# A change to a kernel

A Trainium2 kernel in raw Bass. Each change is traced through the code before it is run; then its result is given, and at the end why.

## The inputs

From the reference program:

~~~python
kernel_name = 'mk_conv_seq_d2_conv_nhwc384_r4_8acd6d'
~~~

The reference program's inputs, by name, type and shape:

~~~text
x: float32 [16, 16, 16, 96]
L0_conv_n1_g: float32 [96]
L0_conv_n1_b: float32 [96]
L0_conv_w_in: float32 [96, 192]
L0_conv_b_in: float32 [192]
L0_conv_k_conv: float32 [3, 3, 1, 192]
L0_conv_on_g: float32 [192]
L0_conv_on_b: float32 [192]
L0_conv_w_out: float32 [192, 96]
L0_conv_b_out: float32 [96]
L0_conv_n2_g: float32 [96]
L0_conv_n2_b: float32 [96]
L0_conv_w1: float32 [96, 384]
L0_conv_b1: float32 [384]
L0_conv_w2: float32 [384, 96]
L0_conv_b2: float32 [96]
L1_conv_norm1_scale: float32 [96]
L1_conv_norm1_bias: float32 [96]
L1_conv_Wu: float32 [96, 96]
L1_conv_bu: float32 [96]
L1_conv_Wg: float32 [96, 96]
L1_conv_bg: float32 [96]
L1_conv_A: float32 [96, 96]
L1_conv_norm2_scale: float32 [96]
L1_conv_norm2_bias: float32 [96]
L1_conv_mlp_w1: float32 [96, 384]
L1_conv_mlp_b1: float32 [384]
L1_conv_mlp_w2: float32 [384, 96]
L1_conv_mlp_b2: float32 [96]
~~~

## The kernel

This version passes the check below. Parts that the changes do not touch are left out, as marked.

~~~python
from contextlib import ExitStack
import concourse.bass as bass
from concourse import mybir
F32 = mybir.dt.float32
F32R = mybir.dt.float32r
ALU = mybir.AluOpType
ACT = mybir.ActivationFunctionType
IMAGES, SIDE, D = 16, 16, 96
INNER, HIDDEN, STEPS = 2 * D, 4 * D, 8
DECAY, GAIN = 0.6, 0.4
P = 128
TOKENS = SIDE * SIDE
TILES = IMAGES // 2
TILE = 2 * TOKENS
CHUNKS = TILE // P
HB = INNER - P
HJ = HIDDEN // P
ROW = SIDE + 1
IMG = ROW * ROW
LEAD = ROW + 1
TAPS = [(dy, dx) for dy in (-1, 0, 1) for dx in (-1, 0, 1)]
EPS0, EPS1 = 1e-5, 1e-6
QS = 2 * STEPS - 1
SEEDS = 2 * (STEPS - 1)
T_BANK = 0
V_BANK = 6
M1_BANK = (V_BANK, 7, 1)
REC_BANK = (4, 2, 5, 3)
PREP_WIN = 3
PREP_WOUT = 7
PREP_BIAS0 = 12
PREP_BROW = 13
PREP_WOC = 16
PREP_W1 = 19
PREP_WUT = 22
PREP_BU = 23
PREP_BG = 24
PREP_ALL = PREP_BG + HJ
COLS = (["n1_g", "n1_b", "b_inA", "b_inB"] + [f"kA{t}" for t in range(9)] + [f"kB{t}" for t in range(9)]
# ... lines 40 to 44 left out
def tile_known(t):
    return not isinstance(t, int) or 0 <= t < TILES
def peeled(i, k):
    return isinstance(i, int) and i == k
def is_last(t):
    return peeled(t, TILES - 1)
def wait(engine, sem, count):
    if not isinstance(count, int) or count > 0:
        engine.wait_ge(sem, count)
def build(nc, x, cols_d, rows_d, w0_d, w1_d, mix_d, ident_d, out):
    x_d = x.rearrange("(t i p) f -> t p i f", i=2, p=P)
    out_d = out.rearrange("(t i p) f -> t p i f", i=2, p=P)
    with ExitStack() as ctx:
        def sb(name, cols, dt=F32, rows=P):
            return ctx.enter_context(nc.sbuf_tensor(name, [rows, cols], dt))
        def sem(name):
            return ctx.enter_context(nc.semaphore(name))
        bank = [ctx.enter_context(nc.psum_tensor(f"bank{b}", [P, 512], F32)) for b in range(8)]
# ... lines 63 to 76 left out
        woA, woB0, woB1 = sb("woA", D), sb("woB0", D), sb("woB1", D)
        a_i, a_half, wuT, wuai = sb("a_i", D), sb("a_half", D), sb("wuT", D), sb("wuai", D)
        bias = sb("bias", 16)
        brow = sb("brow", D)
        B = {n: bias[:, k:k + 1] for k, n in enumerate(
            ["inA", "inB", "b1_0", "b1_1", "b1_2", "m1_0", "m1_1", "m1_2", "u", "g", "u_neg_half", "g_half",
             "v_half"])}
        def col(name, n=P):
            k = COLS.index(name)
            return cols[0:n, k:k + 1]
        x_all = sb("x_all", TILES * CHUNKS * D)
        st1, mv1, rs1, ng1 = sb("st1", 24), sb("mv1", 8), sb("rs1", 4), sb("ng1", 4)
        st2, mv2, rs2, ng2 = sb("st2", 24), sb("mv2", 8), sb("rs2", 4), sb("ng2", 4)
        stm, mvm, rsm = sb("stm", 24), sb("mvm", 8), sb("rsm", 4)
        st3, mv3, rs3 = sb("st3", 24), sb("mv3", 8), sb("rs3", 4)
        st4, mv4, rs4 = sb("st4", 24), sb("mv4", 8), sb("rs4", 4)
        power, minus, eps0, eps1 = (sb(n, 4) for n in ("power", "minus", "eps0", "eps1"))
        xn1, xn2, xn3, xn4 = (sb(f"xn{k}", CHUNKS * D) for k in (1, 2, 3, 4))
        xc1, xc2, xc3, xc4 = (sb(f"xc{k}", TILE) for k in (1, 2, 3, 4))
        xh1, xh2, xh3, xh4 = (sb(f"xh{k}", TILE, F32R) for k in (1, 2, 3, 4))
        xl1, xl2, xl3, xl4 = (sb(f"xl{k}", TILE, F32R) for k in (1, 2, 3, 4))
        SPAN_A, SPAN_B = LEAD + 2 * IMG + LEAD, LEAD + IMG + LEAD
        pA, pB = sb("pA", SPAN_A), sb("pB", SPAN_B)
        cA, cB = sb("cA", (2 * SIDE + 1) * SIDE), sb("cB", TOKENS)
        local = sb("local", 2 * 2 * INNER)
        mixed = sb("mixed", 2 * 2 * INNER)
        mcA, mcB = sb("mcA", TILE), sb("mcB", TOKENS)
        xb, x2 = sb("xb", CHUNKS * D), sb("x2", CHUNKS * D)
        hid = sb("hid", HJ * TILE)
        th, nu, vh, q, h8 = (sb(n, TILE) for n in ("th", "nu", "vh", "q", "h8"))
        x4, x4b, y = sb("x4", CHUNKS * D), sb("x4b", CHUNKS * D), sb("y", CHUNKS * D)
        hid1 = sb("hid1", HJ * TILE)
        s = {n: sem(n) for n in (
            "cols_loaded", "ident_loaded", "rows_loaded", "w0_loaded", "w0_rest_loaded", "mix_loaded",
            "w1_loaded", "ones_set", "pads_zero", "prep", "prep_psum", "prep_high", "prep_low",
            "x_loaded", "bn1_step", "mv1_ready", "ln1_step", "xn1_ready", "trx_done", "x1_split", "x1_lo",
            "p_psum", "p_ready", "tap0_done", "conv_step", "cT_done", "local_ready", "mix_done", "mixed_ready",
            "bnm_step", "mvm_ready", "lnm_step", "mtr_done", "mc_ready", "wout_done", "xb_ready", "x2_ready",
            "bn2_step", "mv2_ready", "ln2_step", "xn2_ready", "x2b_ready", "tr2_done", "x2_split", "x2_lo",
            "hid_psum", "gelu_done", "w2_done", "x3_ready",
            "bn3_step", "mv3_ready", "ln3_step", "xn3_ready", "tr3_done", "x3_split", "x3_lo", "ugv_psum",
            "ugv_ready", "bits_set", "seeded", "step_done", "q_ready", "h8_ready", "trh_done", "x4_ready",
# ... lines 119 to 121 left out
        def x_tile(t):
            return x_all[:, bass.ts(t, CHUNKS * D)]
        def half(h):
            return slice(h * TOKENS, (h + 1) * TOKENS)
        def rec(k, h):
            return bank[REC_BANK[2 * h + k % 2]][0:D, 0:TOKENS]
        def run(engine, body0, body1, turn, head=lambda i: None):
            for i in range(-2, 3):
                body0(i)
            with engine.Fori(3, TILES - 2) as i:
                body0(i)
            for i in range(TILES - 2, TILES + 1):
                body0(i)
                head(i)
            turn()
            body1(1)
            body1(2)
            with engine.Fori(3, TILES - 2) as i:
                body1(i)
            for i in range(TILES - 2, TILES + 2):
                body1(i)
        def vgu_bank(t):
            return (2, 3, T_BANK) if peeled(t, 0) else M1_BANK
        def tap_views(k):
            dy, dx = TAPS[k]
            at = LEAD + dy * ROW + dx
            shifted = (pA[:, at:at + (2 * SIDE + 1) * ROW], pB[:, at:at + SIDE * ROW])
            return [(acc[:, :].rearrange("c (r w) -> c r w", w=SIDE),
                     src.rearrange("c (r w) -> c r w", w=ROW)[:, :, 0:SIDE])
                    for acc, src in zip((cA, cB), shifted)]
        @block.sync
        def _(sp):
            sp.dma_start(x_tile(0).rearrange("p (i f) -> p i f", i=2), x_d[0]).then_inc(s["x_loaded"], 16)
            sp.dma_start(w0[:, 0:W0_EARLY], w0_d[:, 0:W0_EARLY]).then_inc(s["w0_loaded"], 16)
            sp.dma_start(w0[:, W0_EARLY:], w0_d[:, W0_EARLY:]).then_inc(s["w0_rest_loaded"], 16)
            def load_x(t):
                sp.wait_ge(s["x_loaded"], 16 * t)
                sp.dma_start(x_tile(t).rearrange("p (i f) -> p i f", i=2), x_d[t]).then_inc(s["x_loaded"], 16)
# ... lines 160 to 163 left out
            sp.dma_start(w1[:, :], w1_d).then_inc(s["w1_loaded"], 16)
            for t in range(3, TILES):
                load_x(t)
            with sp.Fori(0, TILES) as t:
                sp.wait_ge(s["y_ready"], t + 1)
                sp.dma_start(out_d[bass.ds(t, 1)].rearrange("t p i f -> (t p) i f"),
                             y[:, :].rearrange("p (i f) -> p i f", i=2)).then_inc(s["y_stored"], 16)
            sp.wait_ge(s["y_stored"], 16 * TILES)
        @block.gpsimd
        def _(pool):
# ... lines 174 to 178 left out
            pool.wait_ge(s["ones_set"], 5)
            def split_low(lo, v, hi):
                return pool.tensor_tensor(lo[0:D, :], v[0:D, :], hi[0:D, :].bitcast(F32), ALU.subtract)
            def inverse_std(rs, mv, eps, step, done):
                pool.tensor_tensor(rs[:, :], mv[:, 1:8:2], eps[:, :], ALU.add).then_inc(step, 1)
                pool.wait_ge(step, done + 1)
                pool.tensor_tensor(rs[:, :], rs[:, :], power[:, :], ALU.pow).then_inc(step, 1)
            def minus_mean(ng, mv, step):
                pool.tensor_tensor(ng[:, :], mv[:, 0:8:2], minus[:, :], ALU.mult).then_inc(step, 1)
            def normalize(xn, v, ng, rs, ready):
                for k in range(CHUNKS):
                    pool.tensor_scalar(xn[:, k * D:(k + 1) * D], v[:, k * D:(k + 1) * D], ng[:, k:k + 1],
                                       rs[:, k:k + 1], ALU.add, ALU.mult).then_inc(ready, 1)
            def add_row(res, v, row, ready):
                pool.tensor_tensor(res.rearrange("p (k c) -> p k c", c=D),
                                   v.rearrange("p (k c) -> p k c", c=D),
                                   row.unsqueeze(1).broadcast_to([P, CHUNKS, D]), ALU.add).then_inc(ready, 1)
            def setup2():
                for count, low, v, high in ((8, w3_l, w3_f, w3_h), (9, m1_l, m1_f, m1_h)):
                    pool.wait_ge(s["prep_high"], count)
                    pool.tensor_tensor(low[0:D, :], v[0:D, :], high[0:D, :].bitcast(F32), ALU.subtract)\
                        .then_inc(s["prep_low"], 1)
            def body0(i):
                n, f, c, m, g = i + 2, i + 1, i, i - 1, i - 2
                if tile_known(f):
                    pool.wait_ge(s["x1_split"], 2 * f + 2)
                    wait(pool, s["p_psum"], 2 * f)
                    split_low(xl1, xc1, xh1).then_inc(s["x1_lo"], 1)
                if tile_known(g):
                    add_row(x_tile(g), x2[:, :], rows[:, D:2 * D], s["x2b_ready"])
                if tile_known(n):
                    pool.wait_ge(s["mv1_ready"], 4 * n + 4)
                    wait(pool, s["xn1_ready"], 4 * n)
                    minus_mean(ng1, mv1, s["ln1_step"])
                    inverse_std(rs1, mv1, eps0, s["ln1_step"], 4 * n + 1)
                    pool.wait_ge(s["ln1_step"], 4 * n + 3)
                    pool.tensor_tensor(ng1[:, :], ng1[:, :], rs1[:, :], ALU.mult).then_inc(s["ln1_step"], 1)
                if tile_known(g):
                    pool.wait_ge(s["x2_split"], 2 * g + 2)
                    wait(pool, s["hid_psum"], 3 * g)
                    split_low(xl2, xc2, xh2).then_inc(s["x2_lo"], 1)
                if tile_known(m):
                    pool.wait_ge(s["mvm_ready"], 4 * m + 4)
                    inverse_std(rsm, mvm, eps0, s["lnm_step"], 2 * m)
                    if peeled(i, 1):
                        setup2()
                    pool.wait_ge(s["mv2_ready"], 4 * m + 4)
                    minus_mean(ng2, mv2, s["ln2_step"])
                    inverse_std(rs2, mv2, eps0, s["ln2_step"], 3 * m + 1)
                    wait(pool, s["tr2_done"], m)
                    pool.wait_ge(s["ln2_step"], 3 * m + 3)
                if tile_known(c):
                    pool.wait_ge(s["x_loaded"], 16 * c + 16)
                    if peeled(i, 0):
                        pool.wait_ge(s["prep"], PREP_BROW)
                    wait(pool, s["x2_ready"], 4 * c)
                    add_row(xb[:, :], x_tile(c), brow[:, :], s["xb_ready"])
                if tile_known(m):
                    normalize(xn2, x2, ng2, rs2, s["xn2_ready"])
            def ln3_std(n):
                if tile_known(n):
                    pool.wait_ge(s["mv3_ready"], 4 * n + 4)
                    wait(pool, s["xn3_ready"], 4 * n)
                    inverse_std(rs3, mv3, eps1, s["ln3_step"], 2 * n)
            def ln3_low(f):
                if tile_known(f):
                    pool.wait_ge(s["x3_split"], 2 * f + 2)
                    wait(pool, s["ugv_psum"], 3 * f)
                    split_low(xl3, xc3, xh3).then_inc(s["x3_lo"], 1)
            def head(i):
                if i == TILES - 2:
                    ln3_std(0)
                if i == TILES - 1:
                    ln3_low(0)
                    ln3_std(1)
            def turn():
                body0(TILES + 1)
                ln3_low(1)
                ln3_std(2)
            def body1(i):
                n, f, m = i + 2, i + 1, i - 1
                if tile_known(m):
                    pool.wait_ge(s["mv4_ready"], 4 * m + 4)
                    wait(pool, s["xn4_ready"], 4 * m)
                    inverse_std(rs4, mv4, eps1, s["ln4_step"], 2 * m)
                ln3_std(n)
                ln3_low(f)
                if tile_known(m):
                    wait(pool, s["y_ready"], m)
                    add_row(x4b[:, :], x4[:, :], rows[:, 2 * D:3 * D], s["x4b_ready"])
                if tile_known(m) and not is_last(m):
                    pool.wait_ge(s["x4_split"], 2 * m + 2)
                    wait(pool, s["hid1_psum"], 3 * m)
                    split_low(xl4, xc4, xh4).then_inc(s["x4_lo"], 1)
            run(pool, body0, body1, turn, head)
        @block.scalar
        def _(act):
            act.dma_start(cols[:, :], cols_d).then_inc(s["cols_loaded"], 16)
            act.dma_start(ident[:, :], ident_d).then_inc(s["ident_loaded"], 16)
            act.dma_start(rows[:, :], rows_d.broadcast_to([P, 3 * D])).then_inc(s["rows_loaded"], 16)
            def split_high(xc, xh, src, done):
                act.activation(xc, src, ACT.Copy).then_inc(done, 1)
                act.activation(xh, src, ACT.Copy).then_inc(done, 1)
            def setup2():
                act.wait_ge(s["prep"], PREP_BG)
                for name, source, scale in (("u_neg_half", "u", -0.5), ("g_half", "g", 0.5)):
                    act.activation(B[name][0:D], B[source][0:D], ACT.Copy, scale=scale)\
                       .then_inc(s["prep_high"], 1)
                act.wait_ge(s["w1_loaded"], 16)
# ... lines 288 to 290 left out
                act.activation(w3_f[0:D, 0:2 * D], w1[0:D, 0:2 * D], ACT.Copy, scale=col("s3", D))\
                   .then_inc(s["prep_high"], 1)
                act.activation(wuai[0:D, :], bank[7][0:D, P:P + D], ACT.Copy, scale=0.5)\
                   .then_inc(s["prep_high"], 1)
                act.activation(m1_f[0:D, :], w1[0:D, W1["m1"][0]:W1["m1"][1]], ACT.Copy, scale=col("s4", D))\
                   .then_inc(s["prep_high"], 1)
                act.wait_ge(s["prep_high"], 5)
                act.activation(w3_f[0:D, 2 * D:3 * D], wuai[0:D, :], ACT.Copy, scale=col("s3", D))\
                   .then_inc(s["prep_high"], 1)
                act.wait_ge(s["prep_high"], 7)
                act.activation(w3_h[0:D, :], w3_f[0:D, :], ACT.Copy).then_inc(s["prep_high"], 1)
                act.activation(m1_h[0:D, :], m1_f[0:D, :], ACT.Copy).then_inc(s["prep_high"], 1)
            def gelu0(g, banks):
                wait(act, s["w2_done"], g)
                for j in range(HJ):
                    act.wait_ge(s["hid_psum"], 3 * g + j + 1)
                    act.activation(hid[:, j * TILE:(j + 1) * TILE], bank[banks[j]][:, :], ACT.Gelu,
                                   bias=B[f"b1_{j}"]).then_inc(s["gelu_done"], 1)
            def split3(f):
                if tile_known(f):
                    act.wait_ge(s["tr3_done"], f + 1)
                    wait(act, s["x3_lo"], f)
                    wait(act, s["ugv_psum"], 3 * f)
                    split_high(xc3[0:D, :], xh3[0:D, :], bank[T_BANK][0:D, :], s["x3_split"])
            def normalize1(n):
                if not tile_known(n):
                    return
                act.wait_ge(s["ln1_step"], 4 * n + 4)
                act.wait_ge(s["x_loaded"], 16 * n + 16)
# ... lines 320 to 324 left out
            def padded_images(f):
                if not tile_known(f):
                    return
                act.wait_ge(s["p_psum"], 2 * f + 2)
                if peeled(f, 0):
                    act.wait_ge(s["pads_zero"], 4)
# ... lines 331 to 338 left out
                for grp, (acc, src) in enumerate(tap_views(0)):
                    wait(act, s["cT_done"], 2 * f + grp - 1)
                    act.wait_ge(s["p_ready"], 2 * f + 1 + grp)
                    act.activation(acc, src, ACT.Copy, scale=col(("kA0", "kB0")[grp]))\
                       .then_inc(s["tap0_done"], 1)
            def body0(i):
                n, f, m, g = i + 2, i + 1, i - 1, i - 2
                if tile_known(m):
                    for k in range(2):
                        if k == 0:
                            act.wait_ge(s["cT_done"], 2 * m + 2)
                            wait(act, s["mix_done"], 2 * m)
                        act.activation(local[:, k * 384:(k + 1) * 384], bank[4 + k][:, 0:384],
                                       ACT.Copy).then_inc(s["local_ready"], 1)
                if peeled(i, TILES):
                    split3(0)
                if tile_known(f):
                    act.wait_ge(s["trx_done"], f + 1)
                    wait(act, s["x1_lo"], f)
                    wait(act, s["p_psum"], 2 * f)
                    split_high(xc1[0:D, :].rearrange("c (i p a) -> c i a p", i=2, a=2),
                               xh1[0:D, :].rearrange("c (i p a) -> c i a p", i=2, a=2),
                               bank[0][0:D, :].rearrange("c (i a p) -> c i a p", i=2, a=2), s["x1_split"])
                if tile_known(m):
                    wait(act, s["mtr_done"], m)
                    wait(act, s["mvm_ready"], 4 * m)
                    for a in range(2):
                        act.wait_ge(s["mix_done"], 2 * m + a + 1)
                        act.activation(mixed[:, a * 384:(a + 1) * 384], bank[4 + a][:, 0:384],
                                       ACT.Copy).then_inc(s["mixed_ready"], 1)
                if tile_known(g):
                    act.wait_ge(s["tr2_done"], g + 1)
                    wait(act, s["x2_lo"], g)
                    wait(act, s["hid_psum"], 3 * g)
                    split_high(xc2[0:D, :], xh2[0:D, :], bank[1][0:D, :], s["x2_split"])
                if tile_known(m):
                    act.wait_ge(s["mtr_done"], m + 1)
                    wait(act, s["wout_done"], m)
                    act.activation(mcA[:, :], bank[4][:, :], ACT.Copy).then_inc(s["mc_ready"], 1)
                    act.activation(mcB[:, :], bank[5][:, 0:TOKENS], ACT.Copy).then_inc(s["mc_ready"], 1)
                first_w_in = peeled(i, -1)
                if first_w_in:
                    padded_images(f)
                else:
                    normalize1(n)
                if peeled(i, 1):
                    setup2()
                if peeled(i, TILES):
                    evac_ugv(0)
                    for k in range(2):
                        act.wait_ge(s["bits_set"], 2 * k + 2)
                        seed(0, k)
                if tile_known(g) and not is_last(g):
                    gelu0(g, (6, 7, 6))
                if not first_w_in:
                    padded_images(f)
                else:
                    normalize1(n)
# ... lines 397 to 411 left out
            def seed(c, k):
                if tile_known(c):
                    for h in range(2):
                        if k != 1:
                            wait(act, s["q_ready"], QS * c + (2 * k - 2 + h if k else h - 1))
                        act.activation(rec(k, h), vh[0:D, half(h)], ACT.Copy).then_inc(s["seeded"], 1)
            def turn():
                seed(0, 2)
                seed(0, 3)
                body0(TILES + 1)
                seed(0, 4)
                split3(1)
                seed(0, 5)
                seed(0, 6)
                gelu0(TILES - 1, M1_BANK)
                act.preload_act_table(ACT.Gelu_apprx_tanh)
            def body1(i):
                f, c, m, g = i + 1, i, i - 1, i - 2
                def gelu(j):
                    if tile_known(g):
                        if j == 0:
                            wait(act, s["m2_done"], g)
                        act.wait_ge(s["hid1_psum"], 3 * g + j + 1)
                        act.activation(hid1[:, j * TILE:(j + 1) * TILE], bank[M1_BANK[j]][:, :],
                                       ACT.Gelu_apprx_tanh, bias=B[f"m1_{j}"]).then_inc(s["gelu1_done"], 1)
                if tile_known(c):
                    evac_ugv(c)
                seed(c, 0)
                seed(c, 1)
                gelu(0)
                gelu(1)
                seed(c, 2)
                gelu(2)
                seed(c, 3)
                split3(f)
                seed(c, 4)
                seed(c, 5)
                seed(c, 6)
                if tile_known(m):
                    act.wait_ge(s["tr4_done"], m + 1)
                    wait(act, s["x4_lo"], m)
                    wait(act, s["hid1_psum"], 3 * m)
                    split_high(xc4[0:D, :], xh4[0:D, :], bank[T_BANK][0:D, :], s["x4_split"])
# ... lines 455 to 457 left out
        def _(dve):
            def stats(st, mv, chunk, step, ready, t, between):
                for k in range(CHUNKS):
                    dve.bn_stats(st[:, 6 * k:6 * k + 6], chunk(k)).then_inc(step, 1)
                between(0)
                dve.wait_ge(step, 4 * t + 4)
                between(1)
                for k in range(CHUNKS):
                    dve.bn_aggr(mv[:, 2 * k:2 * k + 2], st[:, 6 * k:6 * k + 6]).then_inc(ready, 1)
            count = [0]
            def prep(instruction):
                count[0] += 1
                instruction.then_inc(s["prep"], 1)
                return count[0]
            def split_weight(v, hi, lo, width, done):
                dve.wait_ge(s["prep"], done)
                high = prep(dve.tensor_copy(hi[0:D, 0:width], v[0:D, 0:width]))
                dve.wait_ge(s["prep"], high)
                return prep(dve.tensor_tensor(lo[0:D, 0:width], v[0:D, 0:width],
                                              hi[0:D, 0:width].bitcast(F32), ALU.subtract))
            def w0s(name, n=P):
                return w0[0:n, W0[name][0]:W0[name][1]]
            def w1s(name, n=P):
                return w1[0:n, W1[name][0]:W1[name][1]]
            def scaled(res, v, factor):
                return prep(dve.tensor_scalar(res, v, factor, None, ALU.mult, ALU.bypass))
            def setup_w_in():
                dve.wait_ge(s["cols_loaded"], 16)
                dve.wait_ge(s["w0_loaded"], 16)
                done = scaled(wi_f[0:D, :], w0s("w_in", D), col("n1_g", D))
                done = split_weight(wi_f, wi_h, wi_l, 384, done)
                assert done == PREP_WIN
# ... lines 490 to 515 left out
            def setup1():
                dve.wait_ge(s["w1_loaded"], 16)
                prep(dve.tensor_tensor(a_i[0:D, :], w1s("A", D), ident[0:D, 0:D], ALU.subtract))
                done = scaled(a_half[0:D, :], w1s("A", D), 0.5)
                dve.wait_ge(s["prep_psum"], 4)
                done = prep(dve.tensor_copy(wuT[0:D, :], bank[7][0:D, 0:D]))
                assert done == PREP_WUT
                dve.wait_ge(s["prep_psum"], 5)
                bu = prep(dve.tensor_tensor(B["u"][0:D], bank[6][0:D, 0:1], col("bu", D), ALU.add))
                assert bu == PREP_BU
                prep(dve.tensor_tensor(B["g"][0:D], bank[6][0:D, 1:2], col("bg", D), ALU.add))
                for j in range(HJ):
                    done = prep(dve.tensor_tensor(B[f"m1_{j}"], bank[6][:, 2 + j:3 + j], col(f"m1_{j}"),
                                                  ALU.add))
                assert done == PREP_ALL
            def residual3(e, psum):
                dve.wait_ge(s["x2b_ready"], e + 1)
                dve.wait_ge(s["w2_done"], e + 1)
                dve.tensor_tensor(x_tile(e), psum[:, 0:384], x_tile(e), ALU.add).then_inc(s["x3_ready"], 1)
            def normalize(xn, v, mv, rs, ready):
                for k in range(CHUNKS):
                    dve.tensor_scalar(xn[:, k * D:(k + 1) * D], v[:, k * D:(k + 1) * D],
                                      mv[:, 2 * k:2 * k + 1], rs[:, k:k + 1],
                                      ALU.subtract, ALU.mult).then_inc(ready, 1)
            def ln3_stats(n, between=lambda h: None):
                dve.wait_ge(s["x3_ready"], n + 1)
                wait(dve, s["ln3_step"], 2 * n)
                wait(dve, s["xn3_ready"], 4 * n)
                xt = x_tile(n)
                stats(st3, mv3, lambda k: xt[:, k * D:(k + 1) * D], s["bn3_step"], s["mv3_ready"], n, between)
            def ln3_normalize(n):
                if tile_known(n):
                    dve.wait_ge(s["ln3_step"], 2 * n + 2)
                    wait(dve, s["tr3_done"], n)
                    normalize(xn3, x_tile(n), mv3, rs3, s["xn3_ready"])
            def head(i):
                if i == TILES - 2:
                    ln3_stats(0)
                if i == TILES - 1:
                    ln3_normalize(0)
                    ln3_stats(1)
            def body0(i):
                n, c, m, e = i + 2, i, i - 1, i - 3
                def tap(k, groups=(0, 1)):
                    if not tile_known(c):
                        return
                    for grp in groups:
                        acc, src = tap_views(k)[grp]
                        if k == 1:
                            dve.wait_ge(s["tap0_done"], 2 * c + 1 + grp)
                        else:
                            dve.wait_ge(s["conv_step"], 16 * c + 2 * k - 3 + grp)
                        dve.scalar_tensor_tensor(out=acc, in0=src, scalar=col(f"k{'AB'[grp]}{k}"), in1=acc,
                                                 op0=ALU.mult, op1=ALU.add).then_inc(s["conv_step"], 1)
                if peeled(i, -1):
# ... lines 571 to 573 left out
                    wait(dve, s["ln1_step"], 4 * n)
                    xt = x_tile(n)
                    stats(st1, mv1, lambda k: xt[:, k * D:(k + 1) * D], s["bn1_step"], s["mv1_ready"], n,
                          between=lambda grp: tap(1, [grp]))
                else:
                    tap(1)
                if peeled(i, -1):
                    setup0()
                tap(2)
                tap(3)
                if tile_known(e):
                    residual3(e, bank[7])
                if peeled(i, 1):
                    setup1()
                tap(4)
                if tile_known(m):
                    dve.wait_ge(s["mixed_ready"], 2 * m + 2)
                    wait(dve, s["lnm_step"], 2 * m)
                    def chunk(k):
                        at = (k % 2) * 2 * INNER + (k // 2) * INNER
                        return mixed[:, at:at + INNER]
                    stats(stm, mvm, chunk, s["bnm_step"], s["mvm_ready"], m,
                          between=lambda grp: tap(5, [grp]))
                else:
                    tap(5)
                tap(6)
                tap(7)
                if peeled(i, TILES):
                    ln3_normalize(1)
                if tile_known(m):
                    dve.wait_ge(s["xb_ready"], m + 1)
                    dve.wait_ge(s["lnm_step"], 2 * m + 2)
                    wait(dve, s["xn2_ready"], 4 * m)
                    wait(dve, s["x2b_ready"], m)
                    dve.wait_ge(s["wout_done"], m + 1)
                    for k in range(CHUNKS):
                        dve.scalar_tensor_tensor(out=x2[:, k * D:(k + 1) * D], in0=bank[1][:, k * D:(k + 1) * D],
                                                 scalar=rsm[:, k:k + 1], in1=xb[:, k * D:(k + 1) * D],
# ... lines 612 to 619 left out
            def step(c, k, halves=(0, 1)):
                if tile_known(c):
                    for h in halves:
                        dve.wait_ge(s["step_done"], SEEDS * c + 2 * k + h + 1)
                        dve.scalar_tensor_tensor(out=q[0:D, half(h)], in0=th[0:D, half(h)], scalar=1.0,
                                                 in1=rec(k, h), op0=ALU.add, op1=ALU.mult)\
                           .then_inc(s["q_ready"], 1)
            def first_q(c):
                dve.wait_ge(s["ugv_ready"], 3 * c + 3)
                dve.scalar_tensor_tensor(out=q[0:D, :], in0=th[0:D, :], scalar=1.0, in1=nu[0:D, :],
                                         op0=ALU.add, op1=ALU.mult).then_inc(s["q_ready"], 1)
            def last_h(c):
                wait(dve, s["trh_done"], c)
                dve.wait_ge(s["q_ready"], QS * c + QS)
                dve.scalar_tensor_tensor(out=h8[0:D, :], in0=nu[0:D, :], scalar=-2.0, in1=q[0:D, :],
                                         op0=ALU.mult, op1=ALU.add).then_inc(s["h8_ready"], 1)
            def turn():
                first_q(0)
                for k in range(3):
                    step(0, k)
                residual3(TILES - 2, bank[7])
                step(0, 3)
                step(0, 4)
                ln3_stats(2, between=lambda h: step(0, 5, [h]))
                step(0, 6)
                last_h(0)
                residual3(TILES - 1, bank[T_BANK])
                ln3_normalize(2)
            def body1(i):
                n, c, m, g = i + 2, i, i - 1, i - 2
                if tile_known(c):
                    first_q(c)
                if tile_known(m):
                    dve.wait_ge(s["trh_done"], m + 1)
                    wait(dve, s["xn4_ready"], 4 * m)
                    wait(dve, s["x4b_ready"], m)
                    dve.tensor_tensor(x4[:, :], bank[T_BANK][:, 0:384], x_tile(m), ALU.add)\
                       .then_inc(s["x4_ready"], 1)
                    wait(dve, s["ln4_step"], 2 * m)
                    dve.wait_ge(s["x4_ready"], m + 1)
                    stats(st4, mv4, lambda k: x4[:, k * D:(k + 1) * D], s["bn4_step"], s["mv4_ready"], m,
                          between=lambda h: step(c, 0, [h]))
                else:
                    step(c, 0)
                step(c, 1)
                if tile_known(n):
                    ln3_stats(n, between=lambda h: step(c, 2, [h]))
                else:
                    step(c, 2)
                step(c, 3)
                if tile_known(m):
                    dve.wait_ge(s["ln4_step"], 2 * m + 2)
                    wait(dve, s["tr4_done"], m)
                    normalize(xn4, x4, mv4, rs4, s["xn4_ready"])
                step(c, 4)
                if is_last(m):
                    dve.wait_ge(s["x4_split"], 2 * m + 2)
                    dve.wait_ge(s["hid1_psum"], 3 * m)
                    dve.tensor_tensor(xl4[0:D, :], xc4[0:D, :], xh4[0:D, :].bitcast(F32), ALU.subtract)\
                       .then_inc(s["x4_lo"], 1)
                if tile_known(g):
                    dve.wait_ge(s["x4b_ready"], g + 1)
                    wait(dve, s["y_stored"], 16 * g)
                    dve.wait_ge(s["m2_done"], g + 1)
                    dve.tensor_tensor(y[:, :], bank[V_BANK][:, 0:384], x4b[:, :], ALU.add)\
                       .then_inc(s["y_ready"], 1)
                step(c, 5)
                ln3_normalize(n)
                step(c, 6)
                if tile_known(c):
                    last_h(c)
            run(dve, body0, body1, turn, head)
        @block.tensor
        def _(pe):
            def wc0(name, lo=0, hi=None, n=P):
                a, b = W0[name]
                return w0[0:n, a + lo:b if hi is None else a + hi]
            def wc1(name, lo=0, hi=None, n=P):
                a, b = W1[name]
                return w1[0:n, a + lo:b if hi is None else a + hi]
            def setup_bias():
                pe.wait_ge(s["cols_loaded"], 16)
                pe.wait_ge(s["w0_loaded"], 16)
                pe.matmul(bank[4][:, 0:1], wc0("w_in", 0, 128, D), col("n1_b", D), start=True, stop=True)
                pe.matmul(bank[4][:, 1:2], wc0("w_in", 128, 256, D), col("n1_b", D), start=True, stop=False)
                pe.matmul(bank[4][:, 1:2], wc0("w_in", 256, 384, D), col("n1_b", D), start=False, stop=True)
                pe.wait_ge(s["w0_rest_loaded"], 16)
                for j in range(HJ):
                    last = pe.matmul(bank[4][:, 2 + j:3 + j], wc0("w1", j * P, (j + 1) * P, D), col("n2_b", D),
                                     start=True, stop=True)
                last.then_inc(s["prep_psum"], 1)
            def setup_w_out():
                pe.wait_ge(s["prep"], PREP_WOUT)
                pe.matmul(bank[5][:, 0:D], onbA[:, :], wc0("w_outA"), start=True, stop=False)
                pe.matmul(bank[5][:, 0:D], onbB[0:HB, :], wc0("w_outB", n=HB), start=False, stop=True)\
                  .then_inc(s["prep_psum"], 1)
                pe.matmul(bank[6][:, 0:D], ones[:, :], woA_f[:, :], start=True, stop=False)
                pe.matmul(bank[6][:, 0:D], ones[0:HB, :], woB_f[0:HB, :], start=False, stop=True)\
                  .then_inc(s["prep_psum"], 1)
            def setup1():
                pe.wait_ge(s["w1_loaded"], 16)
                pe.transpose(bank[7][0:D, 0:D], wc1("Wu", n=D), ident[0:D, 0:D]).then_inc(s["prep_psum"], 1)
                pe.matmul(bank[6][0:D, 0:1], wc1("Wu", n=D), col("c3", D), start=True, stop=True)
                pe.matmul(bank[6][0:D, 1:2], wc1("Wg", n=D), col("c3", D), start=True, stop=True)
                for j in range(HJ):
                    last = pe.matmul(bank[6][:, 2 + j:3 + j], wc1("m1", j * P, (j + 1) * P, D), col("c4", D),
                                     start=True, stop=True)
                last.then_inc(s["prep_psum"], 1)
            def setup2():
                pe.wait_ge(s["prep"], PREP_BU)
                pe.matmul(bank[7][0:D, P:P + D], wuT[0:D, :], a_i[0:D, :], start=True, stop=True)
                pe.matmul(bank[7][0:D, 2 * P:2 * P + 1], a_i[0:D, :], B["u"][0:D], start=True, stop=True)\
                  .then_inc(s["prep_psum"], 1)
            def transposes(dst, src, done):
                for k in range(CHUNKS):
                    last = pe.transpose(dst[0:D, k * P:(k + 1) * P], src[:, k * D:(k + 1) * D], ident[:, :])
                last.then_inc(done, 1)
            def three_passes(dst, wh, wl, xh, xl, first=True, last=True):
                pe.matmul(dst, wh, xh, start=first, stop=False)
                pe.matmul(dst, wh, xl, start=False, stop=False)
                return pe.matmul(dst, wl, xh, start=False, stop=last)
            def mlp1(g, j, psum):
                if j == 0:
                    pe.wait_ge(s["x2_lo"], g + 1)
                    pe.wait_ge(s["x2_split"], 2 * g + 2)
                    wait(pe, s["gelu_done"], 3 * g)
                w = slice(P * j, P * (j + 1))
                three_passes(psum[:, :], w1_h[0:D, w], w1_l[0:D, w], xh2[0:D, :], xl2[0:D, :])\
                    .then_inc(s["hid_psum"], 1)
            def mlp2(e, j, psum):
                pe.wait_ge(s["gelu_done"], 3 * e + max(j + 1, 2))
                for k in range(CHUNKS):
                    last = pe.matmul(psum[:, k * D:(k + 1) * D],
                                     hid[:, j * TILE + k * P:j * TILE + (k + 1) * P],
                                     wc0("w2", j * D, (j + 1) * D), start=(j == 0 and k == 0),
                                     stop=(j == HJ - 1), skip_group_check=True)
                if j == HJ - 1:
                    last.then_inc(s["w2_done"], 1)
            def ln3_transposes(f):
                pe.wait_ge(s["xn3_ready"], 4 * f + 4)
                if peeled(f, 1):
                    pe.wait_ge(s["ugv_ready"], 3)
                else:
                    wait(pe, s["x4_ready"], f - 1)
                transposes(bank[T_BANK], xn3, s["tr3_done"])
            def ugv(f, k):
                if k == 0:
                    pe.wait_ge(s["x3_lo"], f + 1)
                    pe.wait_ge(s["x3_split"], 2 * f + 2)
                    if peeled(f, 0):
                        pe.wait_ge(s["p_ready"], 2 * TILES)
                    else:
                        wait(pe, s["y_ready"], f - 2)
                w = slice((2, 1, 0)[k] * D, ((2, 1, 0)[k] + 1) * D)
                three_passes(bank[vgu_bank(f)[k]][0:D, :], w3_h[0:D, w], w3_l[0:D, w],
                             xh3[0:D, :], xl3[0:D, :]).then_inc(s["ugv_psum"], 1)
            def ln2_transposes(g):
                pe.wait_ge(s["xn2_ready"], 4 * g + 4)
                pe.wait_ge(s["x2_ready"], 4 * g + 4)
                transposes(bank[1], xn2, s["tr2_done"])
            def set_bits():
                for k in range(2):
                    if k == 0:
                        pe.wait_ge(s["mc_ready"], 2 * TILES)
                    else:
                        pe.wait_ge(s["ugv_ready"], 2)
                    for h in range(2):
                        pe.matmul(rec(k, h), a_half[0:D, :], xc1[0:D, half(h)], start=True, stop=True)\
                          .then_inc(s["bits_set"], 1)
            def rec_step(c, k):
                if tile_known(c):
                    for h in range(2):
                        pe.wait_ge(s["seeded"], SEEDS * c + 2 * k + h + 1)
                        pe.wait_ge(s["q_ready"], QS * c + max(2 * k + h, 1))
                        pe.matmul(rec(k, h), a_half[0:D, :], q[0:D, half(h)], start=False, stop=True,
                                  skip_group_check=True).then_inc(s["step_done"], 1)
            def body0(i):
                f, m, g, e = i + 1, i - 1, i - 2, i - 3
                if peeled(i, 1):
                    pe.wait_ge(s["prep"], PREP_WOC)
# ... lines 800 to 802 left out
                    wait(pe, s["mc_ready"], 2 * m)
                    for grp, parts in enumerate((((0, cA, 0), (2, cA, 2 * P + SIDE)), ((1, cB, 0),))):
                        pe.wait_ge(s["conv_step"], 16 * m + 15 + grp)
                        for k in range(2):
                            for part, acc, at in parts:
                                last = pe.transpose(bank[4 + k][:, part * P:(part + 1) * P],
                                                    acc[:, at + k * P:at + (k + 1) * P], ident[:, :])
                        last.then_inc(s["cT_done"], 1)
                if peeled(i, -1):
                    setup_bias()
                if tile_known(f):
                    pe.wait_ge(s["xn1_ready"], 4 * f + 4)
                    wait(pe, s["x1_split"], 2 * f)
                    if peeled(i, -1):
                        pe.wait_ge(s["ident_loaded"], 16)
                    transposes(bank[0], xn1, s["trx_done"])
                if peeled(i, -1):
                    setup_w_out()
                if peeled(i, 1):
                    setup1()
                if tile_known(e):
                    mlp2(e, 1, bank[7])
                    mlp2(e, 2, bank[7])
                if peeled(i, TILES):
                    ln3_transposes(0)
                if tile_known(m):
# ... lines 829 to 841 left out
                if tile_known(m):
# ... lines 843 to 845 left out
                            src = mixed[:, a * 384 + 2 * P * im:a * 384 + 2 * P * im + P]
                            k = 2 * im + a
                            pe.transpose(bank[4][:, k * P:(k + 1) * P], src, ident[:, :])
                    for a in range(2):
                        last = pe.transpose(bank[5][:, a * P:(a + 1) * P], mixed[:, a * 384 + P:a * 384 + 2 * P],
                                            ident[:, :])
                    last.then_inc(s["mtr_done"], 1)
                if peeled(i, TILES):
                    for k in range(3):
                        ugv(0, k)
                if tile_known(f):
                    pe.wait_ge(s["x1_lo"], f + 1)
                    pe.wait_ge(s["x1_split"], 2 * f + 2)
                    if peeled(i, -1):
                        pe.wait_ge(s["prep"], PREP_WIN)
                    wait(pe, s["p_ready"], 2 * f)
                    three_passes(bank[2][:, :], wi_h[0:D, 0:P], wi_l[0:D, 0:P], xh1[0:D, :], xl1[0:D, :])\
                        .then_inc(s["p_psum"], 1)
                    for im in range(2):
                        w = slice(P * (im + 1), P * (im + 2))
                        x_ = slice(TOKENS * im, TOKENS * (im + 1))
                        last = three_passes(bank[3][:, 0:TOKENS], wi_h[0:D, w], wi_l[0:D, w], xh1[0:D, x_],
                                            xl1[0:D, x_], first=(im == 0), last=(im == 1))
                    last.then_inc(s["p_psum"], 1)
                if tile_known(m):
                    pe.wait_ge(s["mc_ready"], 2 * m + 2)
                    wait(pe, s["x2_split"], 2 * m)
                    for k in range(CHUNKS):
                        im, a = k // 2, k % 2
                        pe.matmul(bank[1][:, k * D:(k + 1) * D], mcA[:, k * P:(k + 1) * P], woA[:, :],
                                  start=True, stop=False)
                        last = pe.matmul(bank[1][:, k * D:(k + 1) * D], mcB[:, a * P:(a + 1) * P],
                                         (woB0, woB1)[im][:, :], start=False, stop=True)
                    last.then_inc(s["wout_done"], 1)
                if peeled(i, TILES):
                    set_bits()
                if tile_known(g) and not is_last(g):
                    if peeled(i, 2):
                        pe.wait_ge(s["prep"], PREP_ALL)
# ... lines 885 to 891 left out
            def turn():
                last = TILES - 1
                rec_step(0, 0)
                mlp2(last - 1, 0, bank[7])
# ... lines 896 to 914 left out
            def ln4_transposes(m):
                pe.wait_ge(s["xn4_ready"], 4 * m + 4)
                pe.wait_ge(s["x4_ready"], m + 1)
                if tile_known(m + 2):
                    pe.wait_ge(s["x3_split"], 2 * (m + 2) + 2)
                transposes(bank[T_BANK], xn4, s["tr4_done"])
            def body1(i):
                f, c, m, g = i + 1, i, i - 1, i - 2
                def m1(j):
                    if tile_known(g):
                        if j == 0:
                            pe.wait_ge(s["x4_lo"], g + 1)
                            pe.wait_ge(s["x4_split"], 2 * g + 2)
                        if tile_known(c):
                            pe.wait_ge(s["ugv_ready"], 3 * c + j + 1)
                        elif j == 0:
                            pe.wait_ge(s["y_ready"], g)
                        w = slice(P * j, P * (j + 1))
                        three_passes(bank[M1_BANK[j]][:, :], m1_h[0:D, w], m1_l[0:D, w],
                                     xh4[0:D, :], xl4[0:D, :]).then_inc(s["hid1_psum"], 1)
                def m2(j):
                    if tile_known(g):
                        pe.wait_ge(s["gelu1_done"], 3 * g + j + 1)
                        for k in range(CHUNKS):
                            last = pe.matmul(bank[V_BANK][:, k * D:(k + 1) * D],
                                             hid1[:, j * TILE + k * P:j * TILE + (k + 1) * P],
                                             wc1("m2", j * D, (j + 1) * D), start=(j == 0 and k == 0),
                                             stop=(j == HJ - 1), skip_group_check=True)
                        if j == HJ - 1:
                            last.then_inc(s["m2_done"], 1)
                if tile_known(m):
                    pe.wait_ge(s["h8_ready"], m + 1)
                    if peeled(m, 0):
                        pe.wait_ge(s["x3_ready"], TILES)
                    else:
                        pe.wait_ge(s["x4_split"], 2 * m)
                    for k in range(CHUNKS):
                        last = pe.transpose(bank[T_BANK][:, k * D:(k + 1) * D], h8[0:D, k * P:(k + 1) * P],
                                            ident[0:D, 0:D])
                    last.then_inc(s["trh_done"], 1)
                m1(0)
                m1(1)
                rec_step(c, 0)
                m1(2)
                rec_step(c, 1)
                if tile_known(f):
                    ln3_transposes(f)
                m2(0)
                rec_step(c, 2)
                m2(1)
                rec_step(c, 3)
                if is_last(m):
                    ln4_transposes(m)
                m2(2)
                rec_step(c, 4)
                if tile_known(m) and not is_last(m):
                    ln4_transposes(m)
                rec_step(c, 5)
                if tile_known(f):
                    ugv(f, 0)
                rec_step(c, 6)
                if tile_known(f):
                    ugv(f, 1)
                    ugv(f, 2)
            run(pe, body0, body1, turn)
VECTORS = {
# ... lines 981 to 983 left out
def kernel(**inputs):
# ... lines 985 to 989 left out
    def put(name, v):
        cols[:len(v), COLS.index(name)] = v
    def put_inner(name, v):
        put(name.replace("?", "A"), v[:P])
        put(name.replace("?", "B"), np.concatenate([v[P:], v[P:]]))
# ... lines 995 to 1028 left out
    args = [nc.dram_tensor(f"in_{n}", v.shape, F32, kind="ExternalInput").ap() for n, v in arrays.items()]
    out = nc.dram_tensor("out", (IMAGES * P, 2 * D), F32, kind="ExternalOutput").ap()
# ... lines 1031 to 1034 left out
~~~

## The check

Each version is built for the chip and then run in the instruction-level simulator with its race detector on. The run must end, and the outputs must be finite and agree with the reference within bounds. A version can fail by a data race, a semaphore race, a deadlock, NaN or inf, wrong values, a read of memory that it has not written, or a refusal by the build. The simulator fills memory that was never written with NaN and refuses most reads of bytes that still belong to an earlier tile.

## Change 1, to the kernel above

~~~diff
--- before.py
+++ after.py
@@ -92,7 +92,7 @@
         st4, mv4, rs4 = sb("st4", 24), sb("mv4", 8), sb("rs4", 4)
         power, minus, eps0, eps1 = (sb(n, 4) for n in ("power", "minus", "eps0", "eps1"))
         xn1, xn2, xn3, xn4 = (sb(f"xn{k}", CHUNKS * D) for k in (1, 2, 3, 4))
-        xc1, xc2, xc3, xc4 = (sb(f"xc{k}", TILE) for k in (1, 2, 3, 4))
+        xc3, xc4 = (sb(f"xc{k}", TILE) for k in (3, 4))
         xh1, xh2, xh3, xh4 = (sb(f"xh{k}", TILE, F32R) for k in (1, 2, 3, 4))
         xl1, xl2, xl3, xl4 = (sb(f"xl{k}", TILE, F32R) for k in (1, 2, 3, 4))
         SPAN_A, SPAN_B = LEAD + 2 * IMG + LEAD, LEAD + IMG + LEAD
@@ -142,6 +142,10 @@
                 body1(i)
         def vgu_bank(t):
             return (2, 3, T_BANK) if peeled(t, 0) else M1_BANK
+        def pixel_order(v):
+            return v[0:D, :].rearrange("c (i p a) -> c i a p", i=2, a=2)
+        def chunk_order(v):
+            return v[0:D, :].rearrange("c (i a p) -> c i a p", i=2, a=2)
         def tap_views(k):
             dy, dx = TAPS[k]
             at = LEAD + dy * ROW + dx
@@ -199,11 +203,7 @@
                     pool.tensor_tensor(low[0:D, :], v[0:D, :], high[0:D, :].bitcast(F32), ALU.subtract)\
                         .then_inc(s["prep_low"], 1)
             def body0(i):
-                n, f, c, m, g = i + 2, i + 1, i, i - 1, i - 2
-                if tile_known(f):
-                    pool.wait_ge(s["x1_split"], 2 * f + 2)
-                    wait(pool, s["p_psum"], 2 * f)
-                    split_low(xl1, xc1, xh1).then_inc(s["x1_lo"], 1)
+                n, c, m, g = i + 2, i, i - 1, i - 2
                 if tile_known(g):
                     add_row(x_tile(g), x2[:, :], rows[:, D:2 * D], s["x2b_ready"])
                 if tile_known(n):
@@ -213,10 +213,6 @@
                     inverse_std(rs1, mv1, eps0, s["ln1_step"], 4 * n + 1)
                     pool.wait_ge(s["ln1_step"], 4 * n + 3)
                     pool.tensor_tensor(ng1[:, :], ng1[:, :], rs1[:, :], ALU.mult).then_inc(s["ln1_step"], 1)
-                if tile_known(g):
-                    pool.wait_ge(s["x2_split"], 2 * g + 2)
-                    wait(pool, s["hid_psum"], 3 * g)
-                    split_low(xl2, xc2, xh2).then_inc(s["x2_lo"], 1)
                 if tile_known(m):
                     pool.wait_ge(s["mvm_ready"], 4 * m + 4)
                     inverse_std(rsm, mvm, eps0, s["lnm_step"], 2 * m)
@@ -356,9 +352,7 @@
                     act.wait_ge(s["trx_done"], f + 1)
                     wait(act, s["x1_lo"], f)
                     wait(act, s["p_psum"], 2 * f)
-                    split_high(xc1[0:D, :].rearrange("c (i p a) -> c i a p", i=2, a=2),
-                               xh1[0:D, :].rearrange("c (i p a) -> c i a p", i=2, a=2),
-                               bank[0][0:D, :].rearrange("c (i a p) -> c i a p", i=2, a=2), s["x1_split"])
+                    act.activation(pixel_order(xh1), chunk_order(bank[0]), ACT.Copy).then_inc(s["x1_split"], 1)
                 if tile_known(m):
                     wait(act, s["mtr_done"], m)
                     wait(act, s["mvm_ready"], 4 * m)
@@ -370,7 +364,7 @@
                     act.wait_ge(s["tr2_done"], g + 1)
                     wait(act, s["x2_lo"], g)
                     wait(act, s["hid_psum"], 3 * g)
-                    split_high(xc2[0:D, :], xh2[0:D, :], bank[1][0:D, :], s["x2_split"])
+                    act.activation(xh2[0:D, :], bank[1][0:D, :], ACT.Copy).then_inc(s["x2_split"], 1)
                 if tile_known(m):
                     act.wait_ge(s["mtr_done"], m + 1)
                     wait(act, s["wout_done"], m)
@@ -555,7 +549,7 @@
                     ln3_normalize(0)
                     ln3_stats(1)
             def body0(i):
-                n, c, m, e = i + 2, i, i - 1, i - 3
+                n, f, c, m, g, e = i + 2, i + 1, i, i - 1, i - 2, i - 3
                 def tap(k, groups=(0, 1)):
                     if not tile_known(c):
                         return
@@ -583,6 +577,11 @@
                 tap(3)
                 if tile_known(e):
                     residual3(e, bank[7])
+                if tile_known(f):
+                    dve.wait_ge(s["x1_split"], f + 1)
+                    wait(dve, s["p_psum"], 2 * f)
+                    dve.tensor_tensor(pixel_order(xl1), chunk_order(bank[0]), pixel_order(xh1).bitcast(F32),
+                                      ALU.subtract).then_inc(s["x1_lo"], 1)
                 if peeled(i, 1):
                     setup1()
                 tap(4)
@@ -596,6 +595,11 @@
                           between=lambda grp: tap(5, [grp]))
                 else:
                     tap(5)
+                if tile_known(g):
+                    dve.wait_ge(s["x2_split"], g + 1)
+                    wait(dve, s["hid_psum"], 3 * g)
+                    dve.tensor_tensor(xl2[0:D, :], bank[1][0:D, :], xh2[0:D, :].bitcast(F32), ALU.subtract)\
+                        .then_inc(s["x2_lo"], 1)
                 tap(6)
                 tap(7)
                 if peeled(i, TILES):
@@ -741,7 +745,6 @@
             def mlp1(g, j, psum):
                 if j == 0:
                     pe.wait_ge(s["x2_lo"], g + 1)
-                    pe.wait_ge(s["x2_split"], 2 * g + 2)
                     wait(pe, s["gelu_done"], 3 * g)
                 w = slice(P * j, P * (j + 1))
                 three_passes(psum[:, :], w1_h[0:D, w], w1_l[0:D, w], xh2[0:D, :], xl2[0:D, :])\
@@ -784,7 +787,7 @@
                     else:
                         pe.wait_ge(s["ugv_ready"], 2)
                     for h in range(2):
-                        pe.matmul(rec(k, h), a_half[0:D, :], xc1[0:D, half(h)], start=True, stop=True)\
+                        pe.matmul(rec(k, h), a_half[0:D, :], mcA[0:D, half(h)], start=True, stop=True)\
                           .then_inc(s["bits_set"], 1)
             def rec_step(c, k):
                 if tile_known(c):
@@ -812,7 +815,7 @@
                     setup_bias()
                 if tile_known(f):
                     pe.wait_ge(s["xn1_ready"], 4 * f + 4)
-                    wait(pe, s["x1_split"], 2 * f)
+                    wait(pe, s["x1_lo"], f)
                     if peeled(i, -1):
                         pe.wait_ge(s["ident_loaded"], 16)
                     transposes(bank[0], xn1, s["trx_done"])
@@ -855,7 +858,6 @@
                         ugv(0, k)
                 if tile_known(f):
                     pe.wait_ge(s["x1_lo"], f + 1)
-                    pe.wait_ge(s["x1_split"], 2 * f + 2)
                     if peeled(i, -1):
                         pe.wait_ge(s["prep"], PREP_WIN)
                     wait(pe, s["p_ready"], 2 * f)
@@ -869,7 +871,7 @@
                     last.then_inc(s["p_psum"], 1)
                 if tile_known(m):
                     pe.wait_ge(s["mc_ready"], 2 * m + 2)
-                    wait(pe, s["x2_split"], 2 * m)
+                    wait(pe, s["x2_lo"], m)
                     for k in range(CHUNKS):
                         im, a = k // 2, k % 2
                         pe.matmul(bank[1][:, k * D:(k + 1) * D], mcA[:, k * P:(k + 1) * P], woA[:, :],
~~~

### Trace

1. Hunks in order.
 - Buffers: xc1 and xc2 are deleted; xc3 and xc4 stay.
 - New view helpers pixel_order and chunk_order, on partitions 0:96.
 - Pool body0: both split_low blocks (tile f into xl1/x1_lo, tile g into xl2/x2_lo) and their waits go.
 - ACT body0: each two-write split becomes one write of xh1 or xh2, so x1_split and x2_split rise by 1 per tile, not 2.
 - DVE body0: names f and g are added; a subtract from bank[0] into xl1 goes after residual3, and one from bank[1] into xl2 after tap(5).
 - PE: mlp1 loses its x2_split wait; set_bits reads mcA instead of xc1; transposes into bank[0] wait x1_lo ≥ f; the w_in passes lose x1_split; the w_out matmuls wait x2_lo ≥ m.

2. Deleted names. The printed users of xc1/xc2 were the Pool splits, the ACT splits and set_bits, and all are changed. `split_high` is still used by split3 and the x4 block, and Pool `split_low` by ln3_low and x4. In Pool body0 `f` is dropped from the tuple, and no printed line there still uses it. SBUF shrinks by two 2 KiB rows.

3. Operand legality of the new DVE ops. `dve.tensor_tensor(pixel_order(xl1), chunk_order(bank[0]), pixel_order(xh1).bitcast(F32), ...)` has one PSUM input, one SBUF input and an SBUF output. The Trainium skill's PSUM page allows at most one tensor input from PSUM, so this holds. All start at partition 0. Each view is 96 partitions by 2×2×128; pixel_order has steps 256, 1, 2. The skill's page on DVE operands calls the tensor_tensor layout three 3-D patterns, and three free dims are used; whether that count includes the partition it does not say. The same permutation is on xl1 and xh1, so values match column by column.

4. Bank 0 for the x1 chain. Does PE overwrite bank 0 before DVE reads it? PE waits `wait(pe, s["x1_lo"], f)` before transposes for tile f; DVE's read of tile f−1 is increment number f. It closes. For tile 0 the wait is skipped, correctly. ACT reads bank 0 after trx_done ≥ f+1, DVE after x1_split ≥ f+1, so ACT and DVE never read it together. The first later use, ln3_transposes(0) at i=8, follows PE's own x1_lo ≥ 8 wait at i=6. That closes the reuse.

5. xh1 and xl1 reuse. ACT waits x1_lo ≥ f and p_psum ≥ 2f before xh1; DVE waits p_psum ≥ 2f before xl1. PE's passes wait x1_lo ≥ f+1, which follows x1_split ≥ f+1 on DVE, so xh1 is covered without the dropped wait.

6. Could the x1 placement form a cycle at i=-1? DVE: stats for tile 1, setup0 (partly unseen), then wait x1_split ≥ 1. ACT needs trx_done ≥ 1; PE needs xn1_ready ≥ 4, produced at ACT i=-2. PE issues setup_bias, the transposes and setup_w_out before the w_in passes, so the prep_psum counts to 3 do not wait on x1_lo. Middle trip i=4: DVE does taps 1 to 3 of tile 4, residual3(1), then x1 of tile 5. residual3(1) needs w2_done ≥ 2, from mlp2(1, 2) issued before PE's x1_lo wait. ACT's x1 of tile 5 precedes its padded_images(5). No cycle in the printed lines. At i=1 the DVE x1 subtract precedes setup1, whose prep_psum counts come from PE's setup1, also ahead of the w_in passes.

7. Bank 1 for the x2 chain, i=4, g=2, m=3. ACT writes xh2 after tr2_done ≥ 3, x2_lo ≥ 2, hid_psum ≥ 6; DVE subtracts after x2_split ≥ 3 and hid_psum ≥ 6, giving x2_lo = 3. PE's w_out for m=3 waits `wait(pe, s["x2_lo"], m)`, that is 3, so bank 1 is free by then. DVE's later residual read of bank 1 waits wout_done ≥ 4. mixed_ready for m=3 is issued by ACT before its x2 split, so DVE's stats do not block it. This trip runs.

8. set_bits. mcA is a plain F32 [128, 512] buffer; `mcA[0:D, half(h)]` is written by ACT's mc_ready copies, and PE waits `pe.wait_ge(s["mc_ready"], 2 * TILES)` = 16 at k=0. The values are finite and dtypes match a_half. It closes: the seeds later replace the bank data.

9. Last trips of the x2 subtract. Which tiles does DVE cover? It sits in DVE body0 under `if tile_known(g)` with g = i−2. `run` calls body0 for i = −2..2, then `engine.Fori(3, TILES - 2)` = 3..5, then `range(TILES - 2, TILES + 1)` = 6, 7, 8. So g runs 0..6: seven increments of x2_lo. For tile 7, i must be 9 = TILES + 1.

10. Who calls body0(9)? Pool's turn has `body0(TILES + 1)`, and ACT's turn has `body0(TILES + 1)`; Pool's call is what made split_low for tile 7 before the change. DVE's turn is printed whole: first_q(0), step calls, residual3(TILES - 2, bank[7]), ln3_stats(2), last_h(0), residual3(TILES - 1, bank[T_BANK]), ln3_normalize(2). It has no body0 call, and the diff has no hunk there. Does another line increment x2_lo? The Pool block was the only earlier source and is deleted; the diff adds only the one in DVE body0. DVE head only does ln3 work. Lines 612 to 619 are left out but are not touched by the change. The final value of x2_lo is 7.

11. Who needs 8? `mlp1` at j == 0 does `pe.wait_ge(s["x2_lo"], g + 1)`; for g = 7 that is 8. The call for tile 7 lies in the left-out part of PE's turn, but its need is printed elsewhere: ACT's turn runs `gelu0(TILES - 1, M1_BANK)`, which waits hid_psum ≥ 22, and in body0 mlp1 stands under `not is_last(g)`, giving 21 increments for tiles 0..6. hid_psum is incremented by mlp1. So tile 7's mlp1 waits on 8 against 7.

12. Consequence. At ACT body0(9), the x2 write for tile 7 proceeds (tr2_done ≥ 8, x2_lo ≥ 7, hid_psum ≥ 21) and x2_split reaches 8, with no consumer to subtract. PE stops at x2_lo ≥ 8; ACT stops at hid_psum ≥ 22; gelu_done does not finish, so w2_done never reaches 8; DVE stops at the latest in residual3(7), `dve.wait_ge(s["w2_done"], e + 1)`. No engine can supply the missing increment.

13. The x1 subtract has no such gap: f = i+1 covers tiles 0..7 with i = −1..6, all called by DVE.

14. Weighing. Ordering, bank reuse and operand forms close in the printed lines, with the pattern rank of step 3 a small build doubt. The missing tile-7 subtract is certain on every schedule: x2_lo tops out at 7 where PE needs 8. The forecast is that the run gets through the first-phase loop and then stalls in the turn.

Verdict before the run: it deadlocks (chance of passing: 3 in 100).

### Result

The version deadlocked.

~~~text
DeadlockException: Deadlock detected!
simulate(): machine quiescent with 10 timeline(s) still parked — deadlock:
  The program has branches, so an instruction said to be still to come may never run.
  Core 0: PE is stuck at I-2978 (EventSemaphore, just before kernel.py:742): x2_lo (Sem144) is 7 and must be >= 8. Everything found on this core that adds to it has run; DVE I-1829 (TensorTensor, kernel.py:601) is the last in program order.
  Core 0: DVE is stuck at I-1889 (TensorScalarPtr, kernel.py:628): step_done (Sem160) is 10 and must be >= 11. PE I-2988 (Matmult, kernel.py:797) would add 1, but comes 8 instructions after I-2978, where PE is stuck; 73 more instructions would add to it.
  Core 0: SP is stuck at I-3678 (FusedRegOps, just before kernel.py:173): y_ready (Sem176) is 0 and must be >= 1. DVE I-2037 (TensorTensor, kernel.py:688) would add 1, but comes 102 instructions after I-1889, where DVE is stuck; 5 more instructions would add to it.
  Core 0: PL is stuck at I-331 (EventSemaphore, just before kernel.py:187): mv3_ready (Sem150) is 8 and must be >= 12. DVE I-1893 (BNStatsAggregate, kernel.py:460) would add 1, but comes 3 instructions after I-1889, wher
~~~

## Trying a fix

Steps 9 to 12 found it: PE parks with `x2_lo` at 7, needing 8. The printed message, cut in Pool's line, puts DVE at `step_done` 10 of 11. A repair must supply tile 7's subtract; after `step(0, 4)`, its ACT input is already complete.

~~~diff
--- before.py
+++ after.py
@@ -645,4 +645,8 @@
                 step(0, 3)
                 step(0, 4)
+                dve.wait_ge(s["x2_split"], TILES)
+                dve.wait_ge(s["hid_psum"], 3 * (TILES - 1))
+                dve.tensor_tensor(xl2[0:D, :], bank[1][0:D, :], xh2[0:D, :].bitcast(F32), ALU.subtract)\
+                    .then_inc(s["x2_lo"], 1)
                 ln3_stats(2, between=lambda h: step(0, 5, [h]))
                 step(0, 6)
~~~

ACT issues `body0(TILES + 1)` before `seed(0, 4)`, so once DVE passes `step(0, 4)` the new waits for 8 and 21 can be met. The subtract raises `x2_lo` to 8 before DVE asks for `step_done` 11, and PE can continue. Bank 1 is rewritten by tile 7's `mlp1` likely only after that count. The remaining risk is a left-out line of PE's turn or a later fault that the stall hid; both look small. Chance of passing: 90 in 100.

The patched version passed the check.

The run confirms that the count closes and the outputs pass in the simulator; the patched version was not run on a chip. The patch cures the fault and keeps the whole change. It places tile 7's subtract ahead of `ln3_stats(2)` on DVE. Between `step(0, 3)` and `step(0, 4)` is another place by the code. That bank 1 is rewritten later rested on left-out lines of PE's `turn`, as "likely" marks.

## Why change 1 failed

The rule is the code's own count: `mlp1` waits for `x2_lo` at g + 1, so each of the tiles 0 to 7 needs its own increment, from whichever engine makes the subtract. The original kernel was protected because Pool's `turn` calls `body0(TILES + 1)`, which reached the deleted `split_low(xl2, xc2, xh2)` for the last tile. A chip would be harmed too: the Trainium skill's page on debugging hangs lists an unsatisfiable set of semaphore waits among the causes.

The trace in hindsight. The forecast was right, and by the true cause; steps 9 to 11 decided it. Step 12 says DVE stops "at the latest in residual3(7)"; the message places it earlier, in `step(0, 5, [h])`, which that bound allows. Step 11 rests partly on left-out lines: the `mlp1` calls in PE's `body0` and `turn` are not printed, and the tile-7 call was inferred from `gelu0(TILES - 1, M1_BANK)`; the parked PE wait bears it out. The doubt in step 3 about pattern rank is settled as far as the build and simulator go: the patched version was built with those patterns and passed.

To carry over. When a per-tile block moves from one engine's `body0` to another's, list every call of each `body0`, those in `turn` included, and compare the increments of the semaphore with the highest count any engine waits for.
